# Two transformer layers with routed-expert and block-quantised gated feed-forward parts

A Trainium2 kernel in raw Bass, and a series of changes to it. Each change is traced through the code, then its result is given.

The kernel runs eight batches through two attention and feed-forward layers as one software pipeline: iterations run from `FIRST` to `LAST`, and those in `LOOP` form a hardware loop whose register scales the semaphore counts and indices. Each engine walks the same `STEPS` and takes its part of the tiles and of the pieces in `SCHEDULE`. The tensor engine fills score rings and two side PSUM banks; the vector and scalar engines evacuate them and, with the GPSIMD engine, compute statistics, exponentials and operand splits; the sync engine moves `x0`, the `qx` and `kx` rows and `y_out`. Semaphores such as `filled`, `copied`, `max_done` and `stored` carry running counts worked out from `ORDINAL` or from the batch number, and drains order dependent instructions on one engine.

## The inputs

The reference program's inputs, by name, type and shape:

~~~text
L0_attn_x: float32 [8, 512, 128]
L0_attn_w_qkv: float32 [384, 128]
L0_attn_w_proj: float32 [128, 128]
L0_attn_b_proj: float32 [128]
L0_ffn_Wr: float32 [128, 8]
L0_ffn_br: float32 [8]
L0_ffn_W1: float32 [8, 128, 128]
L0_ffn_b1: float32 [8, 128]
L0_ffn_W2: float32 [8, 128, 128]
L0_ffn_b2: float32 [8, 128]
L1_attn_Wq: float32 [128, 128]
L1_attn_bq: float32 [128]
L1_attn_Wk: float32 [128, 128]
L1_attn_bk: float32 [128]
L1_attn_Wv: float32 [128, 128]
L1_attn_bv: float32 [128]
L1_attn_Wo: float32 [128, 128]
L1_attn_bo: float32 [128]
L1_ffn_w_gate: float32 [352, 128]
L1_ffn_w_up: float32 [352, 128]
L1_ffn_w_down: float32 [128, 352]
~~~

## The kernel

This version passes the check below. Parts that the changes do not touch are left out, as marked.

~~~python
from contextlib import ExitStack
import concourse.bass as bass
from concourse import mybir
P = 128
B, T, D = 8, 512, 128
NT = T // P
H, DH = 16, 8
HG = 4
G = H // HG
E = 8
CAP = B * T // E
I = 352
IP = 384
IC = IP // P
BLOCK = 16
U = H * NT
STEPS = 2 * U
LAG = 28
PVLAG = 3
S_RING, ST_RING, P_RING = 2, 3, 4
QPART = (0, 0, 0, 1, 1, 2)
KPART = (0, 1, 2, 0, 1, 0)
NPROD = len(QPART) * DH
EPS = 1e-5
BIG = -3.0e38
F32, BF16 = mybir.dt.float32, mybir.dt.bfloat16
I32, U32 = mybir.dt.int32, mybir.dt.uint32
ALU = mybir.AluOpType
ACT = mybir.ActivationFunctionType
X = mybir.AxisListType.X
def of_attention(layer, step, piece):
    at = step + layer * U
    return at % STEPS, piece, layer + at // STEPS
SCHEDULE = sorted(
# ... lines 35 to 50 left out
FILLS = {"pvcopy": 0, "load": 0, "ln": 0, "xb": 0, "gate": 0, "xg": 0, "fqx": 0, "fmx": 0, "fqh": 0, "fmh": 0,
         "gu": 2}
ALL_FILLS = [(piece, j) for _, piece, _ in SCHEDULE for j in range(FILLS.get(piece[0], 1))]
BANK = {fill: n % 2 for n, fill in enumerate(ALL_FILLS)}
FIRST, LAST, LOOP = -1, B + 1, range(2, B - 1)
def exists(batch):
    return 0 <= batch < B
def tile_at(i, step, lag):
    n = step - lag
    layer, batch, u = (1, i - 2, n + U) if n < 0 else (0, i, n) if n < U else (1, i - 1, n - U)
    return (layer, batch, u) if exists(batch) else None
def block_at(i, step):
    at = tile_at(i, step, LAG + PVLAG)
    return at[:2] + (at[2] // HG,) if at and at[2] % HG == HG - 1 else None
def pieces_at(i, step):
    return [(piece, back) for at, piece, back in SCHEDULE if at == step and exists(i - back)]
def ordinals():
    n, of = {}, {}
    def event(kind, *key):
        of[(kind,) + key] = n.get(kind, 0)
        n[kind] = n.get(kind, 0) + 1
    for i in range(FIRST, LAST + 1):
        for step in range(STEPS):
            if at := tile_at(i, step, 0):
                event("scores", *at)
            if at := tile_at(i, step, LAG):
                event("scoresT", *at)
            if at := block_at(i, step):
                event("block", *at)
            for piece, back in pieces_at(i, step):
                for j in range(FILLS.get(piece[0], 1)):
                    event(("fill", BANK[piece, j]), piece, i - back, j)
                if piece[0] in ("neg", "pvcopy"):
                    event(piece[0], piece[1], i - back, piece[2])
    return of
ORDINAL = ordinals()
class Now:
    def __init__(self, i, register=None):
        self.i, self.register = i, register
    def linear(self, value, lowest=1):
        v = value(self.i)
        if self.register is None:
            return v
        slope = value(self.i + 1) - v
        assert v >= lowest and all(value(j + 1) - value(j) == slope for j in LOOP[:-1])
        return self.register * slope + v
    def upto(self, kind, layer, batch, u, more=0):
        back = self.i - batch
        return self.linear(lambda i: ORDINAL[kind, layer, i - back, u] + 1 + more)
    def batches(self, back, per=1, more=0):
        return self.linear(lambda i: per * (i - back + 1) + more)
    def fills(self, piece, back, j=0, more=0):
        bank = BANK[piece, j]
        return self.linear(lambda i: ORDINAL[("fill", bank), piece, i - back, j] + 1 + more)
def iterations(engine):
    for i in range(FIRST, LOOP[0]):
        yield Now(i)
    with engine.Fori(0, len(LOOP)) as register:
        yield Now(LOOP[0], register)
    for i in range(LOOP[-1] + 1, LAST + 1):
        yield Now(i)
def two_layers(nc, x, wq0, wk0, wv0, wp0, bp0, wr, br, w1, b1, w2, b2,
               wq1, bq1, wk1, bk1, wv1, bv1, wo1, bo1, wg, wu, wd, out):
    with ExitStack() as ctx:
        def sb(name, shape, dt=F32):
            return ctx.enter_context(nc.sbuf_tensor(name, shape, dt))
        def sem(name):
            return ctx.enter_context(nc.semaphore(name))
        ident = sb("ident", [P, P])
        identb = sb("identb", [P, P], BF16)
# ... lines 121 to 193 left out
        def bank(name):
            return ctx.enter_context(nc.psum_tensor(name, [P, T], F32))
# ... lines 196 to 238 left out
        hq_ready = sem("hq_ready")
        stored = sem("stored")
        SCALE = (float(DH) ** -0.5, float(D) ** -0.5)
        N_CONSTS = 7
        raw, wval, wmagic, wgrid = (prob[:, 0:3, n, 0:IP] for n in range(4))
        raw_loads = [(n, c, w[P * c:min(P * (c + 1), I), :]) for n, w in ((0, wg), (1, wu)) for c in range(IC)]
        qkv_loads = [(wqk[0][0], wq0), (wqk[0][1], wk0), (wv[0], wv0)]
        loads = [(dst[:], src) for dst, src in (
            (wo[0], wp0), (wqk[1][0], wk1), (wqk[1][1], wq1), (wv[1], wv1), (wo[1], wo1), (wr_sb, wr), (w1_sb, w1),
            (w2_sb, w2), (b1_sb, b1), (bo[0], bp0.partition_broadcast(P)), (bo[1], bo1.partition_broadcast(P)),
            (bv1_sb, bv1.partition_broadcast(P)), (br_sb, br.partition_broadcast(P)))]
        loads += [(b2_sb[0:E, :], b2), (bqk1[:, 0:1], bk1), (bqk1[:, 1:2], bq1)]
        def bcast(m, n):
            return m.unsqueeze(len(m.shape)).to_broadcast(list(m.shape) + [n])
        def blocks(m, d):
            return m.rearrange("p t (b k) -> p t b k", k=BLOCK)
        def wait_copied(engine, now, piece, back, j=0):
            engine.wait_ge(copied[BANK[piece, j]], now.fills(piece, back, j))
        def wait_filled(engine, now, piece, back, j=0):
            engine.wait_ge(filled[BANK[piece, j]], now.fills(piece, back, j))
            return ps_side[BANK[piece, j]]
        block = ctx.enter_context(nc.Block())
        @block.sync
        def _(sp):
            sp.sem_inc(stored, 16)
            for dst, src in qkv_loads:
                sp.dma_start(dst[:], src).then_inc(qkv_weights_in, 16)
            sp.wait_ge(raw_zeroed, 1)
            for n, c, src in raw_loads:
                sp.dma_start(raw[0:src.shape[0], n, P * c:P * (c + 1)], src).then_inc(raw_in, 16)
            sp.dma_start(raw[:, 2, 0:I], wd).then_inc(raw_in, 16)
            for dst, src in loads:
                sp.dma_start(dst, src).then_inc(weights_in, 16)
            for now in iterations(sp):
                for step in range(STEPS):
                    for piece, back in pieces_at(now.i, step):
                        kind, batch = piece[0], now.i - back
                        if kind == "load":
                            src = x[bass.ds(now.linear(lambda i: i - back, lowest=0), 1), :, :]
                            if batch > 1:
                                sp.wait_ge(xb_ready[1], now.batches(back + 2))
                            elif batch > 0:
                                sp.wait_ge(xb_ready[0], now.batches(back + 1))
                            sp.dma_start(x0[:, :, :], src.rearrange("b (p t) d -> p (b t) d", t=NT))\
                              .then_inc(x_loaded, 16)
                        if kind in ("q", "k"):
                            layer, j = piece[1], "qk".index(kind)
                            sp.wait_ge(parts_ready[layer], now.batches(back, 2, j - 1))
                            rows = (qx, kx)[j][layer]
                            for n, part in enumerate((QPART, KPART)[j]):
                                sp.dma_start(rows[DH * n:DH * (n + 1), :, :].rearrange("p h t -> p (h t)"),
                                             parts[:, j, part, :]).then_inc(qk_rows[layer], 16)
                        if kind == "neg":
                            _, layer, g = piece
                            before_this = now.upto("neg", layer, batch, g, more=-1) * 16
                            wait_copied(sp, now, piece, back)
                            if not (now.register is None and before_this == 0):
                                sp.wait_ge(neg_rows, before_this)
                            sp.dma_start(qx[layer][NPROD:NPROD + 3, HG * g:HG * (g + 1), :]
                                         .rearrange("p h t -> p (h t)"), negT[:, :]).then_inc(neg_rows, 16)
                        if kind == "down":
                            dst = out[bass.ds(now.linear(lambda i: i - back, lowest=0), 1), :, :]
                            wait_copied(sp, now, piece, back)
                            sp.dma_start(dst.rearrange("b (p t) d -> p (b t) d", t=NT), y_out[:, :, :])\
                              .then_inc(stored, 16)
            sp.wait_ge(stored, 16 * (B + 1))
        @block.gpsimd
        def _(pool):
            gp = nc.gpsimd
            gp.memset(b2_sb[:], 0.0)
            pool.drain()
            gp.memset(raw, 0.0).then_inc(raw_zeroed, 1)
            gp.memset(power[:], -0.5)
            gp.memset(one[:], 1.0)
            gp.memset(ident[:], 0.0)
            gp.memset(identb[:], 0.0)
            gp.memset(upto[:], 1.0)
            gp.memset(before[:], 1.0)
            gp.memset(onesb[:], 1.0)
            gp.memset(elsewhere[:], 0.0)
            pool.drain()
            for m in (ident, identb):
                gp.affine_select(out=m[:], in_=m[:], compare_op=ALU.not_equal, fill=1.0, base=0,
                                 pattern=[[-1, P]], channel_multiplier=1).then_inc(consts_ready, 1)
            gp.affine_select(out=upto[:], in_=upto[:], compare_op=ALU.is_ge, fill=0.0, base=0,
                             pattern=[[1, P]], channel_multiplier=-1).then_inc(consts_ready, 1)
            gp.affine_select(out=before[:], in_=before[:], compare_op=ALU.is_gt, fill=0.0, base=0,
                             pattern=[[1, P]], channel_multiplier=-1).then_inc(consts_ready, 1)
            gp.affine_select(out=elsewhere[:], in_=elsewhere[:], compare_op=ALU.not_equal, fill=BIG, base=0,
                             pattern=[[1, E], [0, P]], channel_multiplier=-1).then_inc(consts_ready, 1)
            gp.iota(iota8[:], pattern=[[0, NT], [1, E]], base=0, channel_multiplier=0).then_inc(consts_ready, 1)
            gp.memset(carry[:], 0.0)
            gp.memset(keepT[:], 0.0)
            gp.memset(otherT[:], 0.0)
            gp.memset(hq[:], 0.0)
# ... lines 334 to 337 left out
                gp.memset(vx[l][:], 0.0)
            pool.drain()
            for l in range(2):
                gp.memset(vx[l][:, :, :, DH:DH + 1], 1.0)
            pool.drain()
            gp.memset(xc[:], 0.0).then_inc(consts_ready, 1)
            def split(part, src, rest, done):
                gp.tensor_tensor(part(0), src, one[:].to_broadcast(list(src.shape)), ALU.mult)
                pool.drain()
                gp.tensor_tensor(rest, src, part(0), ALU.subtract)
                pool.drain()
                gp.tensor_scalar(part(1), rest, 1.0, 0.0, ALU.mult, ALU.add)
                pool.drain()
                gp.tensor_tensor(part(2), rest, part(1), ALU.subtract).then_inc(done, 1)
            def round_and_scale(dst, val, magic, scale, done):
                gp.tensor_tensor(val, val, magic, ALU.add)
                pool.drain()
                gp.tensor_tensor(val, val, magic, ALU.subtract)
                pool.drain()
                gp.tensor_tensor(dst, blocks(val, D), scale, ALU.mult).then_inc(done, 1)
            for now in iterations(pool):
                for step in range(STEPS):
                    for piece, back in pieces_at(now.i, step):
                        kind, batch = piece[0], now.i - back
                        if kind in ("ln", "q", "k", "neg", "xb", "xg", "fqx", "fmx", "fqh", "fmh"):
                            pool.drain()
                        if kind == "ln":
                            n = piece[1]
                            pool.wait_ge(var_ready[n], now.batches(back))
                            gp.tensor_tensor(rstd[:, n, :], var_eps[:, n, :], power[:], ALU.pow)
                            gp.tensor_tensor(xc[:], norm_of[n][:], bcast(moments[:, n, :, 0], D), ALU.subtract)
                            pool.drain()
                            gp.tensor_tensor(xn[:], xc[:], bcast(rstd[:, n, :], D), ALU.mult)\
                              .then_inc(xn_ready[n], 1)
                        if kind in ("q", "k"):
                            layer, j = piece[1], "qk".index(kind)
                            wait_copied(pool, now, piece, back)
                            split(lambda n: parts[:, j, n, :], qk_f[:, j, :], qk_rest[:], parts_ready[layer])
                        if kind == "neg":
                            _, layer, g = piece
                            pool.wait_ge(max_done, now.upto("scores", layer, batch, 16 * g + 15, more=S_RING))
                            split(lambda n: negparts[:, n, :], negmax[:, layer, 16 * g:16 * (g + 1)], negrest[:],
                                  negparts_ready)
                        if kind == "xb":
                            layer = piece[1]
                            if batch > 0:
                                wait_copied(pool, now, ("proj", layer), back + 1)
                            elif layer == 0:
                                pool.wait_ge(weights_in, 16 * len(loads))
                            gp.tensor_tensor(xb[layer][:], norm_of[layer][:],
                                             bo[layer][:].unsqueeze(1).to_broadcast([P, NT, D]), ALU.add)\
                              .then_inc(xb_ready[layer], 1)
                        if kind == "xg":
                            pool.wait_ge(gate_ready, now.batches(back))
                            gp.tensor_tensor(xg[:], xn[:], bcast(gate[:], D), ALU.mult).then_inc(xg_ready, 1)
                        if kind == "fqx":
                            pool.wait_ge(xrec_ready, now.batches(back))
                            gp.tensor_tensor(blocks(xv[:], D), blocks(xn[:], D),
                                             bcast(xrec[:].rearrange("p (t b) -> p t b", t=NT), BLOCK), ALU.mult)\
                              .then_inc(xv_ready, 1)
                        if kind == "fmx":
                            pool.wait_ge(xm_ready, now.batches(back))
                            round_and_scale(blocks(xq[:], D), xv[:], xm[:],
                                            bcast(xscale[:].rearrange("p (t b) -> p t b", t=NT), BLOCK), xq_ready)
                        if kind == "fqh":
                            half = piece[1]
                            ts = slice(2 * half, 2 * half + 2)
                            pool.wait_ge(hrec_ready, now.batches(back, 2, half - 1))
                            gp.tensor_tensor(blocks(hv[:], I), blocks(hid[:, ts, :], I), bcast(hrec[:, ts, :], BLOCK),
                                             ALU.mult).then_inc(hv_ready, 1)
                        if kind == "fmh":
                            half = piece[1]
                            ts = slice(2 * half, 2 * half + 2)
                            pool.wait_ge(hm_ready, now.batches(back, 2, half - 1))
                            round_and_scale(blocks(hq[:, ts, 0:I], I), hv[:], hm[:], bcast(hscale[:, ts, :], BLOCK),
                                            hq_ready)
        @block.scalar
        def _(act):
# ... lines 416 to 418 left out
            for n in range(3):
                act.wait_ge(w_turned, n + 1)
                dst = wgu_T[:, n, 0:I] if n < 2 else wd_T[:].rearrange("p c k -> p (c k)")
                sc.activation(dst, ps_st[n][:, 0:dst.shape[1]], ACT.Copy).then_inc(w_copied, 1)
            for now in iterations(act):
                for step in range(STEPS):
                    if at := tile_at(now.i, step, LAG):
                        u = at[2]
                        kt, hh = u // HG % NT, u % HG
                        act.wait_ge(scoresT_ready, now.upto("scoresT", *at))
                        if hh == 0:
                            act.wait_ge(block_done, now.upto("block", at[0], at[1], u // HG))
                        sc.activation(prob[:, u // HG % P_RING, hh, :], ps_st[u % ST_RING][:], ACT.Exp)\
                          .then_inc(exp_done, 1)
                    for piece, back in pieces_at(now.i, step):
                        kind, batch = piece[0], now.i - back
                        bank_copied = copied[BANK.get((piece, 0), 0)]
                        if kind == "pvcopy":
                            _, layer, g = piece
                            act.wait_ge(block_done, now.upto("block", layer, batch, NT * g + NT - 1, more=P_RING))
                            sc.activation(pv_sb[:], ps_pv[:], ACT.Copy).then_inc(pv_copied, 1)
                        if kind == "neg":
                            ps = wait_filled(act, now, piece, back)
                            if batch > 0 or piece[1:] != (0, 0):
                                act.wait_ge(neg_rows, now.upto("neg", piece[1], batch, piece[2], more=-1) * 16)
                            sc.activation(negT[:], ps[0:48, 0:P // 2].bitcast(BF16), ACT.Copy)\
                              .then_inc(bank_copied, 1)
# ... lines 446 to 461 left out
                        if kind == "gate":
                            act.wait_ge(shifted_ready, now.batches(back))
                            sc.activation(expl[:], shifted[:], ACT.Exp).then_inc(expl_ready, 1)
                        if kind == "h":
# ... lines 466 to 477 left out
        def _(pe):
# ... lines 479 to 491 left out
            def bank_for(now, piece, back, j=0):
                bank = BANK[piece, j]
                before_this = now.fills(piece, back, j, more=-1)
                if not (now.register is None and before_this == 0):
                    pe.wait_ge(copied[bank], before_this)
                return ps_side[bank], filled[bank]
            def turn(ps, src, done):
                for t in range(NT):
                    last = te.transpose(ps[:, P * t:P * (t + 1)], src(t), ident[:])
                last.then_inc(done, 1)
            for now in iterations(pe):
                for step in range(STEPS):
                    if at := tile_at(now.i, step, 0):
                        layer, batch, u = at
                        h, qt = u // NT, u % NT
                        if u == 0:
                            pe.wait_ge(qk_rows[layer], now.linear(
                                lambda i: 16 * 2 * len(QPART) * (i - (now.i - batch) + 1)))
                        pe.wait_ge(max_done, now.upto("scores", *at))
                        te.matmul(ps_s[u % S_RING][:], qx[layer][0:NPROD, h, P * qt:P * (qt + 1)],
                                  kx[layer][0:NPROD, h, :], start=True, stop=True).then_inc(scores_ready, 1)
                    if at := tile_at(now.i, step, LAG):
                        layer, batch, u = at
                        g, kt, hh = u // 16, u // HG % NT, u % HG
                        if u % 16 == 0:
                            pe.wait_ge(neg_rows, now.upto("neg", layer, batch, g) * 16)
                        pe.wait_ge(exp_done, now.upto("scoresT", *at, more=2 if u == 0 else 0))
                        te.matmul(ps_st[u % ST_RING][:], kx[layer][:, HG * g + hh, P * kt:P * (kt + 1)],
                                  qx[layer][:, HG * g + hh, :], start=True, stop=True).then_inc(scoresT_ready, 1)
                    if at := block_at(now.i, step):
                        layer, batch, b = at
                        g, kt = b // NT, b % NT
                        if b == 0:
                            wait_copied(pe, now, ("v", layer), now.i - batch)
                        if kt == 0:
                            pe.wait_ge(pv_copied, now.upto("pvcopy", layer, batch, g))
                        pe.wait_ge(exp_done, now.upto("scoresT", layer, batch, HG * b + HG - 1, more=ST_RING))
                        for hh in range(HG):
                            last = te.matmul(ps_pv[32 * hh:32 * (hh + 1), :], vx[layer][:, kt, HG * g + hh, :],
                                             prob[:, b % P_RING, hh, :], start=(kt == 0), stop=(kt == NT - 1))
                        last.then_inc(block_done, 1)
                    for piece, back in pieces_at(now.i, step):
                        kind, batch = piece[0], now.i - back
                        if kind == "neg":
                            ps, done = bank_for(now, piece, back)
                            pe.wait_ge(negparts_ready, now.upto("neg", piece[1], batch, piece[2]))
                            te.transpose(ps[:, 0:P // 2].bitcast(BF16),
                                         negparts[:].rearrange("p a u -> p (a u)"), identb[:]).then_inc(done, 1)
                        if kind == "o":
                            ps, done = bank_for(now, piece, back)
                            pe.wait_ge(pv_copied, now.upto("pvcopy", piece[1], batch, piece[2], more=1))
                            turn(ps, lambda t: pv_sb[:, P * t:P * (t + 1)], done)
                        if kind == "oT":
# ... lines 545 to 554 left out
                        if kind == "xT":
                            ps, done = bank_for(now, piece, back)
                            pe.wait_ge(xn_ready[piece[1]], now.batches(back))
                            turn(ps, lambda t: xn[:, t, :], done)
                        if kind in ("q", "k"):
                            layer, j = piece[1], "qk".index(kind)
                            ps, done = bank_for(now, piece, back)
                            wait_copied(pe, now, ("xT", layer), back)
                            te.matmul(ps[:], wqk[layer][j][:], xT[:], start=True, stop=True).then_inc(done, 1)
                        if kind == "v":
                            layer = piece[1]
# ... lines 566 to 586 left out
                        if kind == "maskT":
                            ps, done = bank_for(now, piece, back)
                            pe.wait_ge(keep_ready, now.batches(back))
                            for t in range(NT):
                                last = te.transpose(ps[0:E, P * t:P * (t + 1)], keep[:, t, :], ident[:])
                            last.then_inc(done, 1)
                        if kind == "xgT":
                            ps, done = bank_for(now, piece, back)
                            pe.wait_ge(xg_ready, now.batches(back))
                            turn(ps, lambda t: xg[:, t, :], done)
                        if kind == "h":
# ... lines 598 to 602 left out
                            te.matmul(ps[:], w1_sb[:, e, :], xT[:], start=True, stop=False)
                            te.matmul(ps[:], elsewhere[:, e, :], otherT[:], start=False, stop=True).then_inc(done, 1)
                        if kind == "y":
                            ps, done = bank_for(now, piece, back)
# ... lines 607 to 615 left out
                        if kind == "xqT":
                            ps, done = bank_for(now, piece, back)
                            pe.wait_ge(xq_ready, now.batches(back))
                            turn(ps, lambda t: xq[:, t, :], done)
                        if kind == "gu":
                            t = piece[1]
                            for j in range(2):
# ... lines 623 to 625 left out
                                te.matmul(ps[:, 0:I], xT[:, P * t:P * (t + 1)], wgu_T[:, j, 0:I],
                                          start=True, stop=True).then_inc(done, 1)
                        if kind == "hqT":
                            t = piece[1]
                            ps, done = bank_for(now, piece, back)
                            pe.wait_ge(hq_ready, now.batches(back, 2, t // 2 - 1))
                            for c in range(IC):
                                last = te.transpose(ps[:, P * c:P * (c + 1)], hq[:, t, P * c:P * (c + 1)], ident[:])
# ... lines 634 to 644 left out
        def _(dve):
            ve = nc.vector
            def scales(amax, scale, rec, src):
                ve.tensor_reduce(amax, src, X, ALU.max, apply_absolute_value=True)
                dve.drain()
                ve.tensor_scalar(scale, amax, 1.0 / 6.0, 1e-12, ALU.mult, ALU.max)
                dve.drain()
                ve.reciprocal(rec, scale)
                dve.drain()
                return ve.tensor_scalar(rec, rec, 1.0 - 2.0 ** -24, None, ALU.mult)
            def magic_of(magic, val):
                ve.tensor_scalar(magic.bitcast(U32), val.bitcast(U32), 0x7F800000, None, ALU.bitwise_and)
                dve.drain()
                return ve.tensor_scalar(magic, magic, 1.0, 1.5 * 2.0 ** 22, ALU.max, ALU.mult)
# ... lines 659 to 672 left out
            dve.wait_ge(weights_in, 16 * len(loads))
            ve.tensor_scalar(bq1s[:], bqk1[:, 0:1], SCALE[1], None, ALU.mult).then_inc(bias_scaled, 1)
            dve.wait_ge(consts_ready, N_CONSTS)
            for now in iterations(dve):
                for step in range(STEPS):
                    if at := tile_at(now.i, step, 0):
                        layer, _, u = at
                        dve.wait_ge(scores_ready, now.upto("scores", *at))
                        ve.tensor_reduce(negmax[:, layer, u:u + 1], ps_s[u % S_RING][:], X, ALU.max, negate=True)\
                          .then_inc(max_done, 1)
                    for piece, back in pieces_at(now.i, step):
                        kind, batch = piece[0], now.i - back
                        bank_copied = copied[BANK.get((piece, 0), 0)]
                        if kind == "ln":
                            n = piece[1]
                            if n == 0:
                                dve.wait_ge(x_loaded, now.batches(back, 16))
                            for t in range(NT):
                                ve.bn_stats(stats[:, t, :], norm_of[n][:, t, :])
# ... lines 692 to 704 left out
                        if kind == "proj":
                            layer = piece[1]
                            ps = wait_filled(dve, now, piece, back)
                            dve.wait_ge(xb_ready[layer], now.batches(back))
                            ve.tensor_tensor((x1, x3)[layer][:], ps[:].rearrange("p (t d) -> p t d", t=NT),
                                             xb[layer][:], ALU.add).then_inc(bank_copied, 1)
                            dve.drain()
                        if piece == ("v", 1):
# ... lines 713 to 733 left out
                        if kind == "gate":
                            dve.wait_ge(expl_ready, now.batches(back))
                            ve.tensor_reduce(esum[:], expl[:], X, ALU.add)
                            dve.drain()
# ... lines 738 to 760 left out
                        if kind == "fqx":
                            dve.wait_ge(xn_ready[3], now.batches(back))
                            scales(xamax[:], xscale[:], xrec[:], xn[:].rearrange("p t (b k) -> p (t b) k", k=BLOCK))\
                                .then_inc(xrec_ready, 1)
                        if kind == "fmx":
                            dve.wait_ge(xv_ready, now.batches(back))
                            magic_of(xm[:], xv[:]).then_inc(xm_ready, 1)
                        if kind == "gu":
                            t = piece[1]
                            ps_gate, ps_up = ps_side[BANK[piece, 0]], ps_side[BANK[piece, 1]]
                            dve.wait_ge(tanh_ready, now.batches(back, NT, t + 1 - NT))
                            ve.scalar_tensor_tensor(out=silu2[:, t % 2, :], in0=silu2[:, t % 2, :], scalar=1.0,
                                                    in1=ps_gate[:, 0:I], op0=ALU.add, op1=ALU.mult)\
                              .then_inc(bank_copied, 1)
                            dve.drain()
                            wait_filled(dve, now, piece, back, 1)
                            ve.scalar_tensor_tensor(out=hid[:, t, :], in0=silu2[:, t % 2, :], scalar=0.5,
                                                    in1=ps_up[:, 0:I], op0=ALU.mult, op1=ALU.mult)\
                              .then_inc(copied[BANK[piece, 1]], 1)
                        if kind == "fqh":
                            ts = slice(2 * piece[1], 2 * piece[1] + 2)
                            dve.drain()
                            scales(hamax[:, ts, :], hscale[:, ts, :], hrec[:, ts, :], blocks(hid[:, ts, :], I))\
                                .then_inc(hrec_ready, 1)
                        if kind == "fmh":
                            half = piece[1]
                            dve.wait_ge(hv_ready, now.batches(back, 2, half - 1))
                            magic_of(hm[:], hv[:]).then_inc(hm_ready, 1)
                        if kind == "down":
                            ps = wait_filled(dve, now, piece, back)
                            dve.wait_ge(stored, now.batches(back, 16))
                            ve.tensor_tensor(y_out[:], ps[:].rearrange("p (t d) -> p t d", t=NT), x3[:], ALU.add)\
                              .then_inc(bank_copied, 1)
def _contraction_first(w):
    return w.T
def _by_place(w):
    return w.reshape(H, DH, -1).transpose(1, 0, 2).reshape(D, -1)
def kernel(L0_attn_x, L0_attn_w_qkv, L0_attn_w_proj, L0_attn_b_proj, L0_ffn_Wr, L0_ffn_br, L0_ffn_W1, L0_ffn_b1,
           L0_ffn_W2, L0_ffn_b2, L1_attn_Wq, L1_attn_bq, L1_attn_Wk, L1_attn_bk, L1_attn_Wv, L1_attn_bv, L1_attn_Wo,
           L1_attn_bo, L1_ffn_w_gate, L1_ffn_w_up, L1_ffn_w_down):
    import numpy as np
    import concourse.bacc as bacc
    from concourse.bass_utils import run_bass_kernel_spmd
    a = np.asarray
    w = a(L0_attn_w_qkv)
    arrays = {
        "x": a(L0_attn_x),
        "wq0": _by_place(w[0:D]).T, "wk0": _by_place(w[D:2 * D]).T, "wv0": w[2 * D:3 * D].T,
        "wp0": a(L0_attn_w_proj).T, "bp0": a(L0_attn_b_proj),
        "wr": a(L0_ffn_Wr), "br": a(L0_ffn_br),
        "w1": a(L0_ffn_W1).transpose(1, 0, 2), "b1": a(L0_ffn_b1).T,
        "w2": a(L0_ffn_W2).transpose(1, 0, 2), "b2": a(L0_ffn_b2),
        "wq1": _by_place(a(L1_attn_Wq)).T, "bq1": _by_place(a(L1_attn_bq)),
        "wk1": _by_place(a(L1_attn_Wk)).T, "bk1": _by_place(a(L1_attn_bk)),
        "wv1": a(L1_attn_Wv).T, "bv1": a(L1_attn_bv), "wo1": a(L1_attn_Wo).T, "bo1": a(L1_attn_bo),
# ... lines 816 to 819 left out
    for name, array in arrays.items():
        array = np.ascontiguousarray(array)
        maps[f"in_{name}"] = array
        args[name] = nc.dram_tensor(f"in_{name}", array.shape, mybir.dt.from_np(array.dtype), kind="ExternalInput").ap()
    args["out"] = nc.dram_tensor("out_0", (B, T, D), F32, kind="ExternalOutput").ap()
# ... lines 825 to 828 left out
~~~

## The check

Each version is built for the chip and then run in the instruction-level simulator with its race detector on. The run must end, and the outputs must be finite and agree with the reference within bounds. A version can fail by a data race (a PSUM bank conflict among them), a semaphore race, a deadlock, NaN or inf, wrong values, a read of memory that it has not written, or a refusal by the build. The simulator fills memory that was never written with NaN and refuses most reads of bytes that still belong to an earlier tile.

## Change 1, to the kernel above

~~~diff
--- before.py
+++ after.py
@@ -87,13 +87,13 @@
 class Now:
     def __init__(self, i, register=None):
         self.i, self.register = i, register
-    def linear(self, value, lowest=1):
+    def linear(self, value):
         v = value(self.i)
         if self.register is None:
             return v
         slope = value(self.i + 1) - v
-        assert v >= lowest and all(value(j + 1) - value(j) == slope for j in LOOP[:-1])
-        return self.register * slope + v
+        assert all(value(j + 1) - value(j) == slope for j in LOOP[:-1])
+        return self.register * slope + v if v else self.register * slope
     def upto(self, kind, layer, batch, u, more=0):
         back = self.i - batch
         return self.linear(lambda i: ORDINAL[kind, layer, i - back, u] + 1 + more)
@@ -260,7 +260,6 @@
         block = ctx.enter_context(nc.Block())
         @block.sync
         def _(sp):
-            sp.sem_inc(stored, 16)
             for dst, src in qkv_loads:
                 sp.dma_start(dst[:], src).then_inc(qkv_weights_in, 16)
             sp.wait_ge(raw_zeroed, 1)
@@ -274,7 +273,7 @@
                     for piece, back in pieces_at(now.i, step):
                         kind, batch = piece[0], now.i - back
                         if kind == "load":
-                            src = x[bass.ds(now.linear(lambda i: i - back, lowest=0), 1), :, :]
+                            src = x[bass.ds(now.linear(lambda i: i - back), 1), :, :]
                             if batch > 1:
                                 sp.wait_ge(xb_ready[1], now.batches(back + 2))
                             elif batch > 0:
@@ -297,11 +296,12 @@
                             sp.dma_start(qx[layer][NPROD:NPROD + 3, HG * g:HG * (g + 1), :]
                                          .rearrange("p h t -> p (h t)"), negT[:, :]).then_inc(neg_rows, 16)
                         if kind == "down":
-                            dst = out[bass.ds(now.linear(lambda i: i - back, lowest=0), 1), :, :]
+                            dst = out[bass.ds(now.linear(lambda i: i - back), 1), :, :]
                             wait_copied(sp, now, piece, back)
+                            sp.nop(nofuse=True)
                             sp.dma_start(dst.rearrange("b (p t) d -> p (b t) d", t=NT), y_out[:, :, :])\
                               .then_inc(stored, 16)
-            sp.wait_ge(stored, 16 * (B + 1))
+            sp.wait_ge(stored, 16 * B)
         @block.gpsimd
         def _(pool):
             gp = nc.gpsimd
@@ -788,7 +788,8 @@
                             magic_of(hm[:], hv[:]).then_inc(hm_ready, 1)
                         if kind == "down":
                             ps = wait_filled(dve, now, piece, back)
-                            dve.wait_ge(stored, now.batches(back, 16))
+                            if now.register is not None or batch > 0:
+                                dve.wait_ge(stored, now.batches(back, 16, -16))
                             ve.tensor_tensor(y_out[:], ps[:].rearrange("p (t d) -> p t d", t=NT), x3[:], ALU.add)\
                               .then_inc(bank_copied, 1)
 def _contraction_first(w):
~~~

The change drops the initial increment of `stored`, lowers the counts awaited on it by 16, skips the first batch's wait outside the hardware loop, removes the lower bound in `linear`, and adds a `nop` before the output transfer. Two things are to be checked: whether each rewrite of `y_out` waits for the previous batch's store, and whether every count or index from `linear` is right when its starting value is zero.

For batch b the vector engine awaits `now.batches(back, 16, -16)`, which is 16 * (b + 1) - 16 = 16b. With the `sem_inc` gone, only output transfers raise `stored`, 16 each, and transfer b is issued after `wait_copied(sp, now, piece, back)`, whose count comes from write b itself. So 16b is reached only when transfers 0 to b - 1 have fully landed, and batch 0 has none to wait for. The closing `16 * B` is 128, the sum of all eight. The `nop` raises no semaphore.

Layer 1's tiles of a batch run into iteration b + 2 (`(1, i - 2, n + U)`), and `LAST` is `B + 1`, so `down` serves batch i - 2. At i = 2 its count has v = 0 and slope 16: `register * slope` gives 0, 16, 32, 48, 64 for batches 0 to 4, the values wanted. The index into `out` has v = 0 and slope 1, giving 0 to 4. A nonzero v still takes `register * slope + v`, and the dropped bound emitted no instruction.

Verdict: it passes the check.

Result: the version passed the check.

## Change 2, on top of change 1

~~~diff
--- before.py
+++ after.py
@@ -260,6 +260,7 @@
         block = ctx.enter_context(nc.Block())
         @block.sync
         def _(sp):
+            sp.sem_inc(stored, 16)
             for dst, src in qkv_loads:
                 sp.dma_start(dst[:], src).then_inc(qkv_weights_in, 16)
             sp.wait_ge(raw_zeroed, 1)
@@ -298,7 +299,6 @@
                         if kind == "down":
                             dst = out[bass.ds(now.linear(lambda i: i - back), 1), :, :]
                             wait_copied(sp, now, piece, back)
-                            sp.nop(nofuse=True)
                             sp.dma_start(dst.rearrange("b (p t) d -> p (b t) d", t=NT), y_out[:, :, :])\
                               .then_inc(stored, 16)
             sp.wait_ge(stored, 16 * B)
~~~

The change puts back the increment of `stored` by 16 at the start of the sync engine's program and removes the `nop` before the output transfer. Two things are to be checked: whether the vector engine's wait on `stored` holds each write of `y_out` until the previous store has finished, and whether the closing wait for `16 * B` covers the last store.

`sp.sem_inc(stored, 16)` puts `stored` at 16 before any output transfer, so the transfer of batch 0 raises it to 32. The vector engine awaits `now.batches(back, 16, -16)`, which is 16b: 0 for batch 0 and 16 for batch 1. The initial increment alone meets the wait of batch 1. Its other wait, `wait_filled`, counts a fill of the PSUM bank and says nothing of a transfer. The `copied` wait on SP orders transfer 0 after write 0, not write 1 after transfer 0. `y_out` is one buffer with no ring index, so batch 1 may be written into it while transfer 0 is still reading. The Trainium skill's DMA page ties a transfer's end to its full increment, and here that is 32, which this write never awaits.

The closing wait is a second fault: the total is 16 + 8 * 16 = 144, while `16 * B` is 128 and leaves the last transfer uncovered. That matters only at the program's end; the unordered write of batch 1 comes first.

Verdict: it fails with a data race.

Result: the version failed with a data race.

~~~text
RaceCondition: Single-core race (core 0)
WRITE(y_out) without proper synchronization with prior op READ(y_out) that updates stored to 32, but this WRITE only waited on stored >= 0. The prior op is SDMA packets on HWDGE queue of SP (qSPDynamicHW) engines 0,1,2,3,4,5,6,7,8,9,10,11,12,13,14,15 (#106 on engine 0).
Prior Instruction I-264 :  SP DMACopy out=[dt.float32@out_0_set:R[SP_tmp_262][[512, 128], [1, 512]], R64[SP_bcreg1_lo:SP_bcreg1_hi]] in=[dt.float32@y_out_set:[[512, 128], [1, 512]], R64[SP_bcreg1_lo:SP_bcreg1_hi]] queue=qSPDynamicHW mode=Copy oob_is_err=True cce_op=AluOpType.bypass single_packet=False ant_dge_precooked=True  update:S[stored]+=16
[cut]
~~~

## Change 3, on top of change 1

~~~diff
--- before.py
+++ after.py
@@ -274,10 +274,10 @@
                         kind, batch = piece[0], now.i - back
                         if kind == "load":
                             src = x[bass.ds(now.linear(lambda i: i - back), 1), :, :]
-                            if batch > 1:
-                                sp.wait_ge(xb_ready[1], now.batches(back + 2))
-                            elif batch > 0:
-                                sp.wait_ge(xb_ready[0], now.batches(back + 1))
+                            for layer, made in [(layer, now.batches(behind)) for layer, behind in
+                                                ((0, back + 1), (1, back + 2)) if now.i - behind >= 0]:
+                                sp.wait_ge(xb_ready[layer], made)
+                            sp.nop(nofuse=True)
                             sp.dma_start(x0[:, :, :], src.rearrange("b (p t) d -> p (b t) d", t=NT))\
                               .then_inc(x_loaded, 16)
                         if kind in ("q", "k"):
@@ -298,7 +298,6 @@
                         if kind == "down":
                             dst = out[bass.ds(now.linear(lambda i: i - back), 1), :, :]
                             wait_copied(sp, now, piece, back)
-                            sp.nop(nofuse=True)
                             sp.dma_start(dst.rearrange("b (p t) d -> p (b t) d", t=NT), y_out[:, :, :])\
                               .then_inc(stored, 16)
             sp.wait_ge(stored, 16 * B)
~~~

The change makes the load of `x0` wait on both `xb_ready` semaphores where the earlier batches exist, and moves the `nop` from the output transfer to this load. Two things are to be checked: whether both awaited `xb_ready` counts can be reached before this load is issued, and whether the output transfer still starts only after the `copied` count for `y_out`.

For the load of batch b, `(0, back + 1)` awaits `xb_ready[0]` at b and `(1, back + 2)` awaits `xb_ready[1]` at b - 1; `now.i - behind >= 0` drops a wait whose batch does not exist. The second count was awaited already for `batch > 1`. The first is raised by the GPSIMD add that reads `norm_of[0]`, which is `x0`: the `ln` piece with `n == 0` awaits `x_loaded` before reading it. If that add needed a transfer queued on SP behind this load, the load would be issued first and overwrite `x0` under the add. The kernel above, accepted by the race detector, names only `xb_ready[1]` here for `batch > 1`, so the add depends on nothing behind the load. SP, held at this point, therefore withholds nothing that either count needs.

In `down`, `wait_copied(sp, now, piece, back)` still stands directly before the `dma_start`, and the vector write of `y_out` carries that increment. The Trainium skill's DMA page has the issuing sequencer perform the wait before dispatch. The `nop` counted for nothing.

Verdict: it passes the check.

Result: the version passed the check.

## Change 4, to the kernel above

~~~diff
--- before.py
+++ after.py
@@ -301,7 +301,7 @@
                             wait_copied(sp, now, piece, back)
                             sp.dma_start(dst.rearrange("b (p t) d -> p (b t) d", t=NT), y_out[:, :, :])\
                               .then_inc(stored, 16)
-            sp.wait_ge(stored, 16 * (B + 1))
+            sp.wait_ge(stored, 16 * B)
         @block.gpsimd
         def _(pool):
             gp = nc.gpsimd
~~~

The change lowers the sync engine's closing wait on `stored` from `16 * (B + 1)` to `16 * B` and leaves the initial increment in place. Two things are to be checked: whether the closing wait holds until the last store into `out` has landed, and whether the vector engine's waits on `stored` still order each write of `y_out` after the previous store.

`stored` starts with `sp.sem_inc(stored, 16)`, and each of the eight output transfers adds 16, so it ends at 16 + 8 * 16 = 144. The closing wait now asks for `16 * B`, 128, the value after the transfer of batch 6. The vector write of batch 7 already awaits `now.batches(back, 16)`, also 128, and SP issues transfer 7 only after `wait_copied(sp, now, piece, back)` for that write. So 128 is reached before transfer 7 is even issued, and the closing wait holds nothing back. By the Trainium skill's DMA page only a transfer's full increment shows that its data has landed, and no engine awaits 144. The program can end with the last store into `out` still in flight and its increments awaited by nobody.

The writes of `y_out` stay ordered. Batch b awaits 16 * (b + 1), which is the initial 16 plus the full counts of transfers 0 to b - 1, and transfer b cannot be issued before write b. The break is at the closing wait alone.

Verdict: it fails with a semaphore race.

Result: the version failed with a semaphore race.

~~~text
SemaphoreRace: The program ends on core 0 but no engine of the core is ordered after these semaphore increments. Wait for each on core 0 before the program ends (a plain Pool drain also waits for Pool's own DMAs):
  semaphore $151 stored: SP (I-384) (incremented it to 144)
~~~

## Change 5, on top of change 1

~~~diff
--- before.py
+++ after.py
@@ -282,7 +282,11 @@
                               .then_inc(x_loaded, 16)
                         if kind in ("q", "k"):
                             layer, j = piece[1], "qk".index(kind)
-                            sp.wait_ge(parts_ready[layer], now.batches(back, 2, j - 1))
+                            split_by_pool = now.batches(back, 2, j - 1)
+                            if batch > 0:
+                                sp.wait_ge(scoresT_ready, now.upto("scoresT", layer, batch - 1, U - 1))
+                                sp.nop(nofuse=True)
+                            sp.wait_ge(parts_ready[layer], split_by_pool)
                             rows = (qx, kx)[j][layer]
                             for n, part in enumerate((QPART, KPART)[j]):
                                 sp.dma_start(rows[DH * n:DH * (n + 1), :, :].rearrange("p h t -> p (h t)"),
@@ -298,7 +302,6 @@
                         if kind == "down":
                             dst = out[bass.ds(now.linear(lambda i: i - back), 1), :, :]
                             wait_copied(sp, now, piece, back)
-                            sp.nop(nofuse=True)
                             sp.dma_start(dst.rearrange("b (p t) d -> p (b t) d", t=NT), y_out[:, :, :])\
                               .then_inc(stored, 16)
             sp.wait_ge(stored, 16 * B)
~~~

The change makes the `q` and `k` row transfers wait, after the first batch, for the previous batch's last `scoresT_ready` count, adds a `nop` there, and removes the one before the output transfer. Two things are to be checked: whether all `neg` transfers needed for that count precede the wait on the sync engine, and whether the output transfer still follows its `copied` wait.

The added wait asks for the previous batch's scoresT tile `U - 1`. That matmul reads all rows of `kx[layer]` and `qx[layer]` for its head, among them the rows that these transfers overwrite. Its group's first tile, u = 48, awaits `neg_rows` through g = 3, and those transfers are SP's own. If one of them stood behind this `q` or `k` piece in SP's queue, the row transfer would be issued first and overwrite rows that the tile had yet to read. The kernel above issues these transfers after `parts_ready[layer]` alone and is accepted by the race detector, so there that tile is ordered before them and needs nothing that stands behind this point on SP, `neg` transfers included. SP held here keeps back nothing that this count needs, and no circle can form. For batch 0, `if batch > 0:` emits no wait.

The vector write of `y_out` carries `.then_inc(bank_copied, 1)`, and `wait_copied(sp, now, piece, back)` still stands directly before the output `dma_start`. The Trainium skill's DMA page puts such a wait on the issuing sequencer before dispatch. The removed `nop` awaited and raised nothing.

Verdict: it passes the check.

Result: the version passed the check.
